# A change to a kernel

A Trainium2 kernel in Tile for eight cores. Each change is traced through the code before it is run; then its result is given, and at the end why.

## The inputs

From the reference program:

~~~python
kernel_name = 'mk_prb_d1_jaxref_r4_0970cb'
_drawn_inputs = setup_float32
def setup_float32(seed: int=0):
    np.random.seed(seed)
    _w = jnp.asarray
    def _L0_attn_setup():
        import jax, jax.numpy as jnp
        import numpy as np
        B, L, D = (2, 512, 256)
        H, HD = (16, 64)
        LD = 64
        key = jax.random.key(0)
        ks = jax.random.split(key, 6)
        s = lambda fan_in: 1.0 / np.sqrt(fan_in)
        x_bld = jax.random.normal(ks[0], (B, L, D), dtype=jnp.float32)
        Wq = jax.random.normal(ks[1], (D, H, HD), dtype=jnp.float32) * s(D)
        Wkv_down = jax.random.normal(ks[2], (D, LD), dtype=jnp.float32) * s(D)
        Wk_up = jax.random.normal(ks[3], (LD, H, HD), dtype=jnp.float32) * s(LD)
        Wv_up = jax.random.normal(ks[4], (LD, H, HD), dtype=jnp.float32) * s(LD)
        Wout = jax.random.normal(ks[5], (H, HD, D), dtype=jnp.float32) * s(H * HD)
        return {'x_bld': x_bld, 'Wq': Wq, 'Wkv_down': Wkv_down, 'Wk_up': Wk_up, 'Wv_up': Wv_up, 'Wout': Wout}
    _L0_attn_in = _L0_attn_setup()
    def _L0_ffn_setup():
        import jax, jax.numpy as jnp
        import numpy as np
        D_MODEL = 256
        key = jax.random.key(0)
        k_x, k_w, k_a1, k_a2 = jax.random.split(key, 4)
        x = jax.random.normal(k_x, (4, 512, D_MODEL), dtype=jnp.float32)
        weight = jax.random.normal(k_w, (D_MODEL, D_MODEL), dtype=jnp.float32) * 0.02
        aux_weight1 = jax.random.normal(k_a1, (D_MODEL, D_MODEL), dtype=jnp.float32) * 0.02
        aux_weight2 = jax.random.normal(k_a2, (D_MODEL, D_MODEL), dtype=jnp.float32) * 0.02
        bias = jnp.zeros((D_MODEL,), dtype=jnp.float32)
        return {'x': x, 'weight': weight, 'aux_weight1': aux_weight1, 'aux_weight2': aux_weight2, 'bias': bias}
    _L0_ffn_in = _L0_ffn_setup()
    _d = {'L0_attn_x_bld': _L0_attn_in['x_bld'], 'L0_attn_Wq': _L0_attn_in['Wq'], 'L0_attn_Wkv_down': _L0_attn_in['Wkv_down'], 'L0_attn_Wk_up': _L0_attn_in['Wk_up'], 'L0_attn_Wv_up': _L0_attn_in['Wv_up'], 'L0_attn_Wout': _L0_attn_in['Wout'], 'L0_ffn_weight': _L0_ffn_in['weight'], 'L0_ffn_aux_weight1': _L0_ffn_in['aux_weight1'], 'L0_ffn_aux_weight2': _L0_ffn_in['aux_weight2'], 'L0_ffn_bias': _L0_ffn_in['bias']}
    _x0 = _d['L0_attn_x_bld']
    _d['L0_attn_x_bld'] = jax.random.normal(jax.random.fold_in(jax.random.key(0), 1), (8, 1024, 256), dtype=_x0.dtype)
    del _x0
    return _d
def setup_float32(seed=0):
    import zlib
    import numpy as np
    out = dict(_drawn_inputs(seed))
    spreads = {'L0_ffn_bias': (0.0, 0.1)}
    factors = {}
    for name, (base, spread) in spreads.items():
        noise = np.random.default_rng([zlib.crc32(name.encode()), seed]).standard_normal(out[name].shape)
        drawn = base * np.exp(spread * noise) if base else spread * noise
        out[name] = jnp.asarray(drawn.astype(out[name].dtype))
    for name, factor in factors.items():
        out[name] = (out[name] * factor).astype(out[name].dtype)
    return out
def setup_inputs():
    return {k: jnp.asarray(v).astype(jnp.bfloat16) for k, v in setup_float32(0).items()}
~~~

## The kernel

This version passes the check below.

~~~python
import concourse.tile as tile
from concourse import bass, mybir
from concourse.libnrt import PhysicalAddress
from concourse.replica_groups import get_dma_mask_from_physical, logical_to_physical_core_id
BF = mybir.dt.bfloat16
F32 = mybir.dt.float32
ACT = mybir.ActivationFunctionType
ALU = mybir.AluOpType
ET = mybir.EngineType
NC = 4
ORDER = (3, 2, 1, 0)
LAST = ORDER[-1]
def input_shard_spec():
    return {"L0_attn_x_bld": (("core_a", "core_b", "hbm"), None, None)}
def kernel(tc, ins, outs):
    nc = tc.nc
    x = ins["L0_attn_x_bld"]
    out = outs[0]
    with (
        tc.sbuf_pool(name="const", bufs=1) as cp,
        tc.sbuf_pool(name="work", bufs=2) as wp,
        tc.sbuf_pool(name="pp", bufs=8) as pp,
        tc.psum_pool(name="ps", bufs=1) as sps,
        tc.psum_pool(name="po", bufs=1) as ops,
        tc.psum_pool(name="pm", bufs=1) as mps,
    ):
        msgs = [[2 * c, 2 * c + 1] for c in ORDER[:-1]] + [[2 * LAST], [2 * LAST + 1]]
        recv = [cp.tile([128, 8, len(m), 256], BF, name=f"recv{i}") for i, m in enumerate(msgs)]
        with tc.collective(replica_groups=[list(range(8))], shared_outs=[r[:] for r in recv], sems=NC + 1) as cc:
            with tc.manual_schedule(engines={ET.PE, ET.Activation, ET.DVE, ET.Pool}):
                body(tc, nc, cc, ins, x, out, recv, cp, wp, pp, sps, ops, mps)
def body(tc, nc, cc, ins, x, out, recv, cp, wp, pp, sps, ops, mps):
    warm = cp.tile([128, 512], BF, name="warm")
    nc.vector.memset(warm[:], 0.0)
    x_sb = cp.tile([128, 8, 256], BF, name="x_sb")
    xr = x[0].rearrange("(t p) d -> p t d", p=128)
    kw_sb = cp.tile([64, 1024], BF, name="kw_sb")
    wv_sb = cp.tile([64, 1024], BF, name="wv_sb")
    wq_sb = cp.tile([128, 2, 1024], BF, name="wq_sb")
    wqr = ins["L0_attn_Wq"].rearrange("(c p) h k -> p c (h k)", p=128)
    wd_sb = cp.tile([128, 2, 2, 64], BF, name="wd_sb")
    wdr = ins["L0_attn_Wkv_down"].rearrange("(c p) l -> p c l", p=128)
    wo_sb = cp.tile([128, 8, 256], BF, name="wo_sb")
    w1_sb = cp.tile([128, 2, 256], BF, name="w1_sb")
    w2_sb = cp.tile([128, 2, 256], BF, name="w2_sb")
    w3_sb = cp.tile([128, 2, 256], BF, name="w3_sb")
    bias_sb = cp.tile([128, 256], BF, name="bias_sb")
    ident = cp.tile([128, 128], BF, name="ident")
    def ld_x(i, eng):
        eng.dma_start(out=x_sb[:, 2 * i:2 * i + 2, :], in_=xr[:, 2 * i:2 * i + 2, :])
    ld_x(3, nc.sync)
    nc.scalar.dma_start(out=kw_sb[:], in_=ins["L0_attn_Wk_up"].rearrange("c h k -> c (h k)"))
    ld_x(0, nc.sync)
    nc.scalar.dma_start(out=wq_sb[:, :, 0:512], in_=wqr[:, :, 0:512])
    ld_x(1, nc.sync)
    nc.scalar.dma_start(out=wd_sb[:, :, 0, :], in_=wdr)
    ld_x(2, nc.sync)
    nc.sync.dma_start(out=wq_sb[:, :, 512:1024], in_=wqr[:, :, 512:1024])
    nc.sync.dma_start(out=wv_sb[:], in_=ins["L0_attn_Wv_up"].rearrange("c h k -> c (h k)"))
    nc.sync.dma_start(out=wo_sb[:], in_=ins["L0_attn_Wout"].rearrange("(j s) k o -> (s k) j o", s=2))
    nc.sync.dma_start(out=w1_sb[:], in_=ins["L0_ffn_weight"].rearrange("(c p) o -> p c o", p=128))
    nc.sync.dma_start(out=w2_sb[:], in_=ins["L0_ffn_aux_weight1"].rearrange("(c p) o -> p c o", p=128))
    nc.sync.dma_start(out=w3_sb[:], in_=ins["L0_ffn_aux_weight2"].rearrange("(c p) o -> p c o", p=128))
    nc.sync.dma_start(out=bias_sb[:], in_=ins["L0_ffn_bias"][None, :].to_broadcast([128, 256]))
    nhalf = cp.tile([128, 2], F32, name="nhalf")
    nc.gpsimd.memset(nhalf[:], -0.5)
    nc.gpsimd.memset(ident[:], 1.0)
    nc.gpsimd.affine_select(out=ident[:], in_=ident[:], pattern=[[-1, 128]], compare_op=ALU.is_equal,
                            fill=0.0, base=0, channel_multiplier=1)
    wkbd = cp.tile([128, 8, 128], BF, name="wkbd")
    wvbd = cp.tile([128, 8, 128], BF, name="wvbd")
    nc.vector.memset(wkbd[:], 0.0)
    nc.vector.memset(wvbd[:], 0.0)
    lat_aug = cp.tile([128, 8, 65], BF, name="lat_aug")
    nc.vector.memset(lat_aug[:, :, 64:65], 1.0)
    flip = [0]
    def stage(shape, dt):
        flip[0] += 1
        n = ("m", "s0", "o", "s1", "s2")[flip[0] % 5]
        return {"m": mps, "o": ops}.get(n, sps).tile(shape, dt, name=n)
    def stage2(shape, dt):
        flip[0] += 1
        return (mps, sps)[flip[0] % 2].tile(shape, dt, name=("m", "s2")[flip[0] % 2])
    def stage_m(shape, dt):
        return ops.tile(shape, dt, name="o")
    def misc(shape, dt):
        return mps.tile(shape, dt, name="m")
    st = cp.tile([128, 8, 6], F32, name="st")
    mv = cp.tile([128, 8, 2], F32, name="mv")
    rstd = cp.tile([128, 8, 1], F32, name="rstd")
    xn = cp.tile([128, 8, 256], BF, name="xn")
    xnT = cp.tile([128, 2, 1024], BF, name="xnT")
    def ln_stats(i):
        for t in (2 * i, 2 * i + 1):
            nc.vector.bn_stats(out=st[:, t, :], in_=x_sb[:, t, :])
            nc.vector.bn_aggr(out=mv[:, t, :], in_=st[:, t, :])
        t2 = slice(2 * i, 2 * i + 2)
        nc.gpsimd.tensor_scalar_add(rstd[:, t2, :], mv[:, t2, 1:2], 1e-5)
        nc.gpsimd.tensor_tensor(out=rstd[:, t2, :], in0=rstd[:, t2, :], in1=nhalf[:, :, None], op=ALU.pow)
    def ln_norm(i, eng):
        for t in (2 * i, 2 * i + 1):
            eng.tensor_scalar(out=xn[:, t, :], in0=x_sb[:, t, :], scalar1=mv[:, t, 0:1],
                              scalar2=rstd[:, t, :], op0=ALU.subtract, op1=ALU.mult)
    def evac(eng, out_, in_):
        if eng == "A":
            nc.scalar.copy(out=out_, in_=in_)
        else:
            nc.vector.tensor_copy(out=out_, in_=in_)
    def xn_t(i, alloc, eng):
        pt = alloc([128, 2, 2, 128], BF)
        for c in range(2):
            for k in range(2):
                nc.tensor.transpose(pt[:, c, k, :], xn[:, 2 * i + k, c * 128:(c + 1) * 128], ident[:])
        evac(eng, xnT[:, :, i * 256:(i + 1) * 256], pt[:].rearrange("p c k q -> p c (k q)"))
    wqT = cp.tile([128, 8, 2, 128], BF, name="wqT")
    wqk = cp.tile([128, 2, 8, 128], BF, name="wqk")
    wvo = cp.tile([128, 8, 256], BF, name="wvo")
    w12T = cp.tile([128, 2, 256], BF, name="w12T")
    w1T = cp.tile([128, 2, 256], BF, name="w1T")
    wf = cp.tile([128, 2, 256], BF, name="wf")
    xf = cp.tile([128, 8, 256], F32, name="xf")
    def kv_t(dst, src, alloc, engs):
        pt = alloc([128, 8, 64], BF)
        for j in range(8):
            nc.tensor.transpose(pt[:, j, :], src[:, j * 128:(j + 1) * 128], ident[0:64, 0:64])
        for a in range(2):
            for s in range(2):
                h = slice(s * 64, s * 64 + 64)
                evac(engs[a], dst[h, 4 * a:4 * a + 4, h], pt[h, 4 * a:4 * a + 4, :])
    def wq_t(jj, alloc, eng):
        pt = alloc([128, 2, 2, 128], BF)
        for k in range(2):
            for c in range(2):
                nc.tensor.transpose(pt[:, k, c, :], wq_sb[:, c, (2 * jj + k) * 128:(2 * jj + k + 1) * 128], ident[:])
        evac(eng, wqT[:, 2 * jj:2 * jj + 2].rearrange("p a b c -> p (a b c)"), pt[:].rearrange("p a b c -> p (a b c)"))
    def wqk_mm(half, c, alloc, eng):
        pw = alloc([128, 4, 128], F32)
        for i in range(4):
            j = 4 * half + i
            nc.tensor.matmul(pw[:, i, :], lhsT=wqT[:, j, c, :], rhs=wkbd[:, j, :], start=True, stop=True)
        evac(eng, wqk[:, c, 4 * half:4 * half + 4, :], pw[:])
    latT = cp.tile([128, 1024], BF, name="latT")
    def lat(i, alloc, engs):
        pl = alloc([128, 384], F32)
        q = slice(i * 256, i * 256 + 256)
        for c in range(2):
            nc.tensor.matmul(pl[:, 0:256], lhsT=wd_sb[:, c, :, :].rearrange("p a l -> p (a l)"),
                             rhs=xnT[:, c, q], start=(c == 0), stop=(c == 1))
        for k in range(2):
            t = 2 * i + k
            for c in range(2):
                nc.tensor.matmul(pl[:, 256 + 64 * k:320 + 64 * k], lhsT=xnT[:, c, t * 128:(t + 1) * 128],
                                 rhs=wd_sb[:, c, 0, :], start=(c == 0), stop=(c == 1))
        evac(engs[0], latT[:, q], pl[:, 0:256])
        evac(engs[1], lat_aug[:, 2 * i:2 * i + 2, 0:64], pl[:, 256:384].rearrange("p (a b) -> p a b", a=2))
    def wvo_mm(i, eng="D"):
        pw = misc([128, 2, 256], F32)
        for k in range(2):
            nc.tensor.matmul(pw[:, k, :], lhsT=wvbd[:, 2 * i + k, :], rhs=wo_sb[:, 2 * i + k, :], start=True, stop=True)
        evac(eng, wvo[:, 2 * i:2 * i + 2], pw[:])
    def w1_t():
        pt = misc([128, 2, 2, 128], BF)
        for c in range(2):
            for k in range(2):
                nc.tensor.transpose(pt[:, k, c, :], w1_sb[:, c, k * 128:(k + 1) * 128], ident[:])
        nc.vector.tensor_copy(out=w1T[:].rearrange("p a b -> p (a b)"), in_=pt[:].rearrange("p a b c -> p (a b c)"))
    def wf_mm(dst, lh, rh):
        pw = misc([128, 2, 256], F32)
        for m in range(2):
            for c in range(2):
                nc.tensor.matmul(pw[:, m, :], lhsT=lh[:, c, m * 128:(m + 1) * 128], rhs=rh[:, c, :],
                                 start=(c == 0), stop=(c == 1))
        nc.vector.tensor_copy(out=dst[:], in_=pw[:])
    hbs = {}
    def ffn_a(i):
        pf = misc([128, 2, 256], F32)
        for k in range(2):
            for c in range(2):
                t = 2 * i + k
                nc.tensor.matmul(pf[:, k, :], lhsT=xnT[:, c, t * 128:(t + 1) * 128], rhs=wf[:, c, :],
                                 start=(c == 0), stop=(c == 1))
        hbs[i] = wp.tile([128, 2, 256], F32, name="hb")
        nc.vector.tensor_add(hbs[i][:], pf[:], bias_sb[:, None, :].to_broadcast([128, 2, 256]))
    def ffn_b(i):
        nc.scalar.activation(out=hbs[i][:], in_=hbs[i][:], func=ACT.Tanh)
        nc.gpsimd.tensor_add(xf[:, 2 * i:2 * i + 2, :], hbs[i][:], x_sb[:, 2 * i:2 * i + 2, :])
    qT = cp.tile([128, NC, 8, 256], BF, name="qT")
    def qproj2(c, j, eng="D", alloc=misc):
        pq = alloc([128, 2, 256], F32)
        for i in range(2):
            for k in range(2):
                nc.tensor.matmul(pq[:, i, :], lhsT=wqk[:, k, j + i, :], rhs=xnT[:, k, c * 256:(c + 1) * 256],
                                 start=(k == 0), stop=(k == 1))
        evac(eng, qT[:, c, j:j + 2, :], pq[:])
    def qproj(c, j, pq):
        for k in range(2):
            nc.tensor.matmul(pq, lhsT=wqk[:, k, j, :], rhs=xnT[:, k, c * 256:(c + 1) * 256],
                             start=(k == 0), stop=(k == 1))
        return lambda: nc.vector.tensor_copy(out=qT[:, c, j, :], in_=pq)
    rall = cp.tile([128, NC, 8, 2, 2], F32, name="rall")
    outt = cp.tile([128, NC, 2, 256], BF, name="outt")
    ons = {c: cp.tile([128, 2, 8, 128], BF, name=f"on{c}") for c in range(NC)}
    oTs = {c: cp.tile([128, 8, 256], BF, name=f"oT{c}") for c in range(NC)}
    def y_half(c, qb):
        py = misc([128, 256], F32)
        for j in range(8):
            nc.tensor.matmul(py[:], lhsT=oTs[c][:, j, qb * 128:(qb + 1) * 128], rhs=wvo[:, j, :],
                             start=(j == 0), stop=(j == 7))
        nc.vector.tensor_add(outt[:, c, qb], py[:], xf[:, 2 * c + qb, :])
    def send(ci, c, tt):
        lo, hi = tt[0] - 2 * c, tt[-1] - 2 * c + 1
        for arm in tc.SwitchCoreId([ET.Pool, ET.SP], n=128):
            me = arm.logical % 8
            base = arm.logical - me
            dst = logical_to_physical_core_id(base, arm.node_id_4)
            dpa = PhysicalAddress.from_phys(dst, node_id=arm.node_id_4)
            if me == 0:
                orr = out.rearrange("b (t p) d -> p b t d", p=128)
                nc.sync.dma_start(out=orr[:, 0, tt[0]:tt[-1] + 1, :], in_=outt[:, c, lo:hi])
            else:
                mask = get_dma_mask_from_physical(arm.pa.phys, dst)
                cc.remote_dma(recv[ci][:, me], outt[:, c, lo:hi], remote_sem=cc.sems[ci],
                              pid=dpa.pnc, routing_id=dpa.rid, dma_engine_mask=mask)
    def receive(ci, tt, engs):
        for arm in tc.SwitchCoreId([ET.Pool, ET.SP, ET.Activation], n=128):
            me = arm.logical % 8
            base = arm.logical - me
            dst = logical_to_physical_core_id(base, arm.node_id_4)
            if me == 0:
                cc.wait_entry_barrier(synchronizes=[recv[ci][:]])
                inc = 0
                for r in range(1, 8):
                    p = logical_to_physical_core_id(base + r, arm.node_id_4)
                    inc += bin(get_dma_mask_from_physical(p, dst)).count("1")
                cc.wait_inc(cc.sems[ci], inc, acquire=[recv[ci][:]])
                orr = out.rearrange("b (t p) d -> p b t d", p=128)
                for i, t in enumerate(tt):
                    engs[i].dma_start(out=orr[:, 1:8, t, :], in_=recv[ci][:, 1:8, i, :])
    sflip = [0]
    def s_part(c, j, g):
        sflip[0] += 1
        n = sflip[0] % (2 if c == LAST else 3)
        sp = sps.tile([128, 2, 512], F32, name=f"s{n}")
        pt = pp.tile([128, 2, 512], BF, name="pt")
        if g < c:
            blocks = [(2 * g, 0, 0), (2 * g + 1, 256, 0)]
            w = 512
        else:
            blocks = [(2 * c, 0, 0), (2 * c + 1, 256, 128)]
            w = 384
        for kb, col, q0 in blocks:
            for s in range(2):
                h = slice(s * 64, s * 64 + 64)
                nc.tensor.matmul(sp[:, s, col:col + 256 - q0], lhsT=latT[h, kb * 128:(kb + 1) * 128],
                                 rhs=qT[h, c, j, q0:256], start=True, stop=True)
        nc.scalar.activation(out=pt[:, :, 0:w], in_=sp[:, :, 0:w], func=ACT.Exp, scale=0.125)
        if g == c:
            v = pt[:].rearrange("p s (b q) -> p s b q", b=2)[:, :, :, 0:128]
            nc.gpsimd.affine_select(out=v, in_=v, pattern=[[0, 2], [0, 2], [1, 128]], compare_op=ALU.is_ge,
                                    fill=0.0, base=0, channel_multiplier=-1)
        return pt, blocks
    pos = {}
    seen = {}
    def pv_part(c, j, pt, blocks):
        first = (c, j) not in pos
        if first:
            pos[c, j] = (misc if c == LAST and j % 2 else stage_m)([128, 2, 2, 65], F32)
            seen[c, j] = 0
        po = pos[c, j]
        for kb, col, q0 in blocks:
            for qb in range(q0 // 128, 2):
                for s in range(2):
                    o = col + qb * 128 - q0
                    nc.tensor.matmul(po[:, qb, s, :], lhsT=pt[:, s, o:o + 128], rhs=lat_aug[:, kb, :],
                                     start=first, stop=True, skip_group_check=True)
                    first = False
        seen[c, j] += 1
        if seen[c, j] == c + 1:
            nc.vector.reciprocal(out=rall[:, c, j], in_=po[:, :, :, 64])
            nc.vector.tensor_mul(ons[c][:, :, j, :].rearrange("p b (s k) -> p b s k", s=2), po[:, :, :, 0:64],
                                 rall[:, c, j][:, :, :, None].to_broadcast([128, 2, 2, 64]))
            return True
        return False
    def tr(items, extra=()):
        pt = misc([128, 2, 2, 256], BF)
        for i, (c, j) in enumerate(items):
            for qb in range(2):
                nc.tensor.transpose(pt[:, 0, i, qb * 128:(qb + 1) * 128], ons[c][:, qb, j, :], ident[:])
        ev = [f(pt[:, 1].bitcast(F32).rearrange("p a b -> p (a b)")) for f in extra]
        for i, (c, j) in enumerate(items):
            nc.vector.tensor_copy(out=oTs[c][:, j, :], in_=pt[:, 0, i, :])
        for e in ev:
            e()
    ws = sps.tile([128, 2, 512], F32, name="s2")
    for _ in range(6):
        nc.tensor.matmul(ws[:, 0, :], lhsT=warm[:, 0:128], rhs=warm[:], start=True, stop=True)
    def dummy(n):
        pd = mps.tile([128, 256], F32, name="m")
        for _ in range(n):
            nc.tensor.matmul(pd[:], lhsT=warm[:, 0:128], rhs=warm[:, 0:256], start=True, stop=True)
    ln_stats(3)
    kv_t(wkbd, kw_sb, stage, "AA")
    wq_t(0, stage, "A")
    wq_t(1, stage, "A")
    ln_stats(0)
    nc.gpsimd.tensor_copy(out=wd_sb[:, :, 1, :], in_=wd_sb[:, :, 0, :])
    ln_norm(3, nc.vector)
    xn_t(3, stage, "A")
    ln_stats(1)
    wqk_mm(0, 0, stage, "A")
    wqk_mm(0, 1, stage, "A")
    ln_norm(0, nc.vector)
    xn_t(0, stage, "A")
    ln_stats(2)
    lat(3, stage, "DD")
    qproj2(3, 0, "A", stage)
    ln_norm(1, nc.vector)
    lat(0, stage, "DD")
    xn_t(1, stage, "A")
    ln_norm(2, nc.vector)
    G = []
    for c in ORDER:
        for j in range(8):
            G += [(c, j, g) for g in [c] + list(range(c))]
    B = [G[i:i + 2] for i in range(0, len(G), 2)]
    nb = len(B)
    start = {c: min(b for b in range(nb) if any(g[0] == c for g in B[b])) for c in ORDER}
    fill = {}
    def L(f, *a):
        return lambda *b: f(*a, *b)
    PRE, MID, POST = 0, 1, 2
    ext = {}
    def put(b, pos, f):
        fill.setdefault((b, pos), []).append(f)
    def place(slots, fs):
        n = len(slots)
        for i, f in enumerate(fs):
            put(*slots[(i * n) // len(fs)], f)
    c1, c2, c3 = (start[c] for c in ORDER[1:])
    put(0, POST, L(lat, 1, misc, "DD"))
    put(0, POST, L(xn_t, 2, stage_m, "D"))
    put(0, POST, L(lat, 2, misc, "DD"))
    put(0, POST, L(wq_t, 2, stage_m, "D"))
    put(1, PRE, L(wq_t, 3, misc, "D"))
    put(1, PRE, L(qproj2, 3, 2, "D", stage_m))
    put(1, POST, L(wqk_mm, 1, 0, misc, "D"))
    put(2, PRE, L(wqk_mm, 1, 1, misc, "D"))
    put(3, POST, L(qproj2, 3, 4))
    put(4, PRE, L(qproj2, 3, 6))
    for k in range(NC - 1):
        for j in range(8):
            ext[ORDER[k], j] = L(qproj, ORDER[k + 1], j)
    place([(b, PRE) for b in range(6, c1 + 1, 2)][:6],
          [L(kv_t, wvbd, wv_sb, misc, "DD"), L(w1_t), L(wvo_mm, 0), L(wf_mm, w12T, w2_sb, w1T), L(wvo_mm, 1),
           L(wf_mm, wf, w12T, w3_sb)])
    sl = [(c1, PRE)]
    for b in range(c1, c2, 3):
        sl += [(b + 1, POST), (b + 2, MID)]
    place(sl, [L(wvo_mm, 2), L(wvo_mm, 3), L(ffn_a, 3), L(ffn_a, 2), L(y_half, 3, 0), L(y_half, 3, 1),
               L(ffn_a, 1), L(ffn_a, 0)])
    for i, d in ((3, 4), (2, 6), (1, 11), (0, 13)):
        put(c1 + d, POST, L(ffn_b, i))
    put(c2 + 2, POST, L(y_half, 2, 0))
    put(c2 + 4, POST, L(y_half, 2, 1))
    put(c3 + 2, MID, L(y_half, 1, 0))
    put(c3 + 3, MID, L(y_half, 1, 1))
    for k, b in ((0, c2), (1, c2 + 7), (2, c3 + 4)):
        c = ORDER[k]
        put(b, POST, L(send, k, c, (2 * c, 2 * c + 1)))
    for k, b in ((0, c2 + 3), (1, c3 + 3), (2, c3 + 5)):
        c = ORDER[k]
        put(b, POST, L(receive, k, (2 * c, 2 * c + 1), (nc.sync, nc.sync)))
    ylast = {}
    def tail_tile():
        if 0 not in ylast:
            ylast[0] = sps.tile([128, 2, 512], F32, name="s2")
        return ylast[0]
    def y_last(j):
        py = tail_tile()[:, 0, :].rearrange("p (b d) -> p b d", b=2)
        for qb in range(2):
            nc.tensor.matmul(py[:, qb, :], lhsT=oTs[LAST][:, j, qb * 128:(qb + 1) * 128], rhs=wvo[:, j, :],
                             start=(j == 0 and qb == 0), stop=(j == 7), skip_group_check=True)
    tsl = [0]
    def tr_last(items):
        pt = tail_tile()[:, 1, :].bitcast(BF)
        for (c, j) in items:
            o = 256 * (tsl[0] % 4)
            tsl[0] += 1
            for qb in range(2):
                nc.tensor.transpose(pt[:, o + qb * 128:o + (qb + 1) * 128], ons[c][:, qb, j, :], ident[:])
            nc.vector.tensor_copy(out=oTs[c][:, j, :], in_=pt[:, o:o + 256])
    pend = {}
    done, older, ys = [], [], []
    b = 0
    while b < nb or pend or done or older or ys:
        if b < nb:
            pend[b] = [(g, s_part(*g)) for g in B[b]]
        pv = sorted(pend.pop(b - 1, []), key=lambda z: (z[0][1], z[0][2] == z[0][0]))
        if b > nb:
            older, done = older + done, []
        last = older and older[0][0] == LAST
        if older and not last:
            tr(older, [ext[d] for d in older if d in ext])
        for j in ys:
            y_last(j)
        ys = []
        for f in fill.pop((b, PRE), []):
            f()
        new = []
        for i in range(2):
            if i < len(pv):
                (g, (pt, blocks)) = pv[i]
                if pv_part(g[0], g[1], pt, blocks):
                    new.append(g[:2])
            if i == 0:
                if last:
                    tr_last(older)
                    ys = [j for (c, j) in older]
                for f in fill.pop((b, MID), []):
                    f()
        done, older = new, done
        for f in fill.pop((b, POST), []):
            f()
        b += 1
    assert not fill, fill
    c = LAST
    for qb in range(2):
        nc.vector.tensor_add(outt[:, c, qb], tail_tile()[:, 0, 256 * qb:256 * qb + 256], xf[:, 2 * c + qb, :])
        send(NC - 1 + qb, c, (2 * c + qb,))
    receive(NC - 1, (2 * c,), (nc.sync,))
    receive(NC, (2 * c + 1,), (nc.scalar,))
~~~

## The check

Each version is built for the chip and then run in the instruction-level simulator with its race detector on. The run must end, and the outputs must be finite and agree with the reference within bounds. A version can fail by a data race, a semaphore race, a deadlock, NaN or inf, wrong values, a read of memory that it has not written, or a refusal by the build. The simulator fills memory that was never written with NaN and refuses most reads of bytes that still belong to an earlier tile. Tile gives a tile its slot at its first write; tiles of one tag take their slots in the order in which the code first writes them, while other ready work may be reordered; a deadlock over slots is found when the kernel is built.

## Change 1, to the kernel above

~~~diff
--- before.py
+++ after.py
@@ -78,13 +78,9 @@
         flip[0] += 1
         n = ("m", "s0", "o", "s1", "s2")[flip[0] % 5]
         return {"m": mps, "o": ops}.get(n, sps).tile(shape, dt, name=n)
-    def stage2(shape, dt):
-        flip[0] += 1
-        return (mps, sps)[flip[0] % 2].tile(shape, dt, name=("m", "s2")[flip[0] % 2])
-    def stage_m(shape, dt):
-        return ops.tile(shape, dt, name="o")
+    bank = ["m"]
     def misc(shape, dt):
-        return mps.tile(shape, dt, name="m")
+        return {"m": mps, "o": ops}[bank[0]].tile(shape, dt, name=bank[0])
     st = cp.tile([128, 8, 6], F32, name="st")
     mv = cp.tile([128, 8, 2], F32, name="mv")
     rstd = cp.tile([128, 8, 1], F32, name="rstd")
@@ -185,18 +181,13 @@
         nc.scalar.activation(out=hbs[i][:], in_=hbs[i][:], func=ACT.Tanh)
         nc.gpsimd.tensor_add(xf[:, 2 * i:2 * i + 2, :], hbs[i][:], x_sb[:, 2 * i:2 * i + 2, :])
     qT = cp.tile([128, NC, 8, 256], BF, name="qT")
-    def qproj2(c, j, eng="D", alloc=misc):
+    def qproj(c, j, eng="D", alloc=misc):
         pq = alloc([128, 2, 256], F32)
         for i in range(2):
             for k in range(2):
                 nc.tensor.matmul(pq[:, i, :], lhsT=wqk[:, k, j + i, :], rhs=xnT[:, k, c * 256:(c + 1) * 256],
                                  start=(k == 0), stop=(k == 1))
         evac(eng, qT[:, c, j:j + 2, :], pq[:])
-    def qproj(c, j, pq):
-        for k in range(2):
-            nc.tensor.matmul(pq, lhsT=wqk[:, k, j, :], rhs=xnT[:, k, c * 256:(c + 1) * 256],
-                             start=(k == 0), stop=(k == 1))
-        return lambda: nc.vector.tensor_copy(out=qT[:, c, j, :], in_=pq)
     rall = cp.tile([128, NC, 8, 2, 2], F32, name="rall")
     outt = cp.tile([128, NC, 2, 256], BF, name="outt")
     ons = {c: cp.tile([128, 2, 8, 128], BF, name=f"on{c}") for c in range(NC)}
@@ -236,10 +227,7 @@
                 orr = out.rearrange("b (t p) d -> p b t d", p=128)
                 for i, t in enumerate(tt):
                     engs[i].dma_start(out=orr[:, 1:8, t, :], in_=recv[ci][:, 1:8, i, :])
-    sflip = [0]
-    def s_part(c, j, g):
-        sflip[0] += 1
-        n = sflip[0] % (2 if c == LAST else 3)
+    def s_part(c, j, g, n):
         sp = sps.tile([128, 2, 512], F32, name=f"s{n}")
         pt = pp.tile([128, 2, 512], BF, name="pt")
         if g < c:
@@ -264,7 +252,7 @@
     def pv_part(c, j, pt, blocks):
         first = (c, j) not in pos
         if first:
-            pos[c, j] = (misc if c == LAST and j % 2 else stage_m)([128, 2, 2, 65], F32)
+            pos[c, j] = misc([128, 2, 2, 65], F32)
             seen[c, j] = 0
         po = pos[c, j]
         for kb, col, q0 in blocks:
@@ -281,16 +269,11 @@
                                  rall[:, c, j][:, :, :, None].to_broadcast([128, 2, 2, 64]))
             return True
         return False
-    def tr(items, extra=()):
-        pt = misc([128, 2, 2, 256], BF)
-        for i, (c, j) in enumerate(items):
-            for qb in range(2):
-                nc.tensor.transpose(pt[:, 0, i, qb * 128:(qb + 1) * 128], ons[c][:, qb, j, :], ident[:])
-        ev = [f(pt[:, 1].bitcast(F32).rearrange("p a b -> p (a b)")) for f in extra]
-        for i, (c, j) in enumerate(items):
-            nc.vector.tensor_copy(out=oTs[c][:, j, :], in_=pt[:, 0, i, :])
-        for e in ev:
-            e()
+    def tr(c, j):
+        pt = misc([128, 256], BF)
+        for qb in range(2):
+            nc.tensor.transpose(pt[:, qb * 128:(qb + 1) * 128], ons[c][:, qb, j, :], ident[:])
+        nc.vector.tensor_copy(out=oTs[c][:, j, :], in_=pt[:])
     ws = sps.tile([128, 2, 512], F32, name="s2")
     for _ in range(6):
         nc.tensor.matmul(ws[:, 0, :], lhsT=warm[:, 0:128], rhs=warm[:], start=True, stop=True)
@@ -313,63 +296,11 @@
     xn_t(0, stage, "A")
     ln_stats(2)
     lat(3, stage, "DD")
-    qproj2(3, 0, "A", stage)
+    qproj(3, 0, "A", stage)
     ln_norm(1, nc.vector)
     lat(0, stage, "DD")
     xn_t(1, stage, "A")
     ln_norm(2, nc.vector)
-    G = []
-    for c in ORDER:
-        for j in range(8):
-            G += [(c, j, g) for g in [c] + list(range(c))]
-    B = [G[i:i + 2] for i in range(0, len(G), 2)]
-    nb = len(B)
-    start = {c: min(b for b in range(nb) if any(g[0] == c for g in B[b])) for c in ORDER}
-    fill = {}
-    def L(f, *a):
-        return lambda *b: f(*a, *b)
-    PRE, MID, POST = 0, 1, 2
-    ext = {}
-    def put(b, pos, f):
-        fill.setdefault((b, pos), []).append(f)
-    def place(slots, fs):
-        n = len(slots)
-        for i, f in enumerate(fs):
-            put(*slots[(i * n) // len(fs)], f)
-    c1, c2, c3 = (start[c] for c in ORDER[1:])
-    put(0, POST, L(lat, 1, misc, "DD"))
-    put(0, POST, L(xn_t, 2, stage_m, "D"))
-    put(0, POST, L(lat, 2, misc, "DD"))
-    put(0, POST, L(wq_t, 2, stage_m, "D"))
-    put(1, PRE, L(wq_t, 3, misc, "D"))
-    put(1, PRE, L(qproj2, 3, 2, "D", stage_m))
-    put(1, POST, L(wqk_mm, 1, 0, misc, "D"))
-    put(2, PRE, L(wqk_mm, 1, 1, misc, "D"))
-    put(3, POST, L(qproj2, 3, 4))
-    put(4, PRE, L(qproj2, 3, 6))
-    for k in range(NC - 1):
-        for j in range(8):
-            ext[ORDER[k], j] = L(qproj, ORDER[k + 1], j)
-    place([(b, PRE) for b in range(6, c1 + 1, 2)][:6],
-          [L(kv_t, wvbd, wv_sb, misc, "DD"), L(w1_t), L(wvo_mm, 0), L(wf_mm, w12T, w2_sb, w1T), L(wvo_mm, 1),
-           L(wf_mm, wf, w12T, w3_sb)])
-    sl = [(c1, PRE)]
-    for b in range(c1, c2, 3):
-        sl += [(b + 1, POST), (b + 2, MID)]
-    place(sl, [L(wvo_mm, 2), L(wvo_mm, 3), L(ffn_a, 3), L(ffn_a, 2), L(y_half, 3, 0), L(y_half, 3, 1),
-               L(ffn_a, 1), L(ffn_a, 0)])
-    for i, d in ((3, 4), (2, 6), (1, 11), (0, 13)):
-        put(c1 + d, POST, L(ffn_b, i))
-    put(c2 + 2, POST, L(y_half, 2, 0))
-    put(c2 + 4, POST, L(y_half, 2, 1))
-    put(c3 + 2, MID, L(y_half, 1, 0))
-    put(c3 + 3, MID, L(y_half, 1, 1))
-    for k, b in ((0, c2), (1, c2 + 7), (2, c3 + 4)):
-        c = ORDER[k]
-        put(b, POST, L(send, k, c, (2 * c, 2 * c + 1)))
-    for k, b in ((0, c2 + 3), (1, c3 + 3), (2, c3 + 5)):
-        c = ORDER[k]
-        put(b, POST, L(receive, k, (2 * c, 2 * c + 1), (nc.sync, nc.sync)))
     ylast = {}
     def tail_tile():
         if 0 not in ylast:
@@ -389,40 +320,177 @@
             for qb in range(2):
                 nc.tensor.transpose(pt[:, o + qb * 128:o + (qb + 1) * 128], ons[c][:, qb, j, :], ident[:])
             nc.vector.tensor_copy(out=oTs[c][:, j, :], in_=pt[:, o:o + 256])
-    pend = {}
-    done, older, ys = [], [], []
-    b = 0
-    while b < nb or pend or done or older or ys:
-        if b < nb:
-            pend[b] = [(g, s_part(*g)) for g in B[b]]
-        pv = sorted(pend.pop(b - 1, []), key=lambda z: (z[0][1], z[0][2] == z[0][0]))
-        if b > nb:
-            older, done = older + done, []
-        last = older and older[0][0] == LAST
-        if older and not last:
-            tr(older, [ext[d] for d in older if d in ext])
-        for j in ys:
-            y_last(j)
-        ys = []
-        for f in fill.pop((b, PRE), []):
-            f()
-        new = []
-        for i in range(2):
-            if i < len(pv):
-                (g, (pt, blocks)) = pv[i]
-                if pv_part(g[0], g[1], pt, blocks):
-                    new.append(g[:2])
-            if i == 0:
-                if last:
-                    tr_last(older)
-                    ys = [j for (c, j) in older]
-                for f in fill.pop((b, MID), []):
-                    f()
-        done, older = new, done
-        for f in fill.pop((b, POST), []):
-            f()
-        b += 1
-    assert not fill, fill
+    G = []
+    for c in ORDER:
+        for j in range(8):
+            G += [(c, j, g) for g in [c] + list(range(c))]
+    B = [G[i:i + 2] for i in range(0, len(G), 2)]
+    nb = len(B)
+    start = {c: min(b for b in range(nb) if any(g[0] == c for g in B[b])) for c in ORDER}
+    X2PE, PE2X, SW, COL = 0.16, 0.20, 0.217, 0.000513
+    T = {"pe": 9.2, "A": 9.2, "D": 9.8, "Pool": 9.2}
+    rdy = {("q", ORDER[0], 0): 9.2, ("q", ORDER[0], 1): 9.2, ("lat", 3): 9.2, ("lat", 0): 9.8, "xn1": 9.8, "xn3": 9.0,
+           "xn0": 9.0, "wq0": 9.0, "wo": 10.0, "w1": 10.5}
+    free = {"o": 9.2, "m": 9.2, 0: 9.2, 1: 9.2, 2: 9.2}
+    fillers = []
+    def F(name, cols, f, deps, evs, outs, deadline=99):
+        fillers.append(dict(name=name, cost=cols * COL, f=f, deps=deps, evs=evs, outs=outs, dl=deadline))
+    def L(f, *a):
+        return lambda: f(*a)
+    def q_fill(c, j, dl):
+        F(f"q{c}{j}", 1024, L(qproj, c, j), [f"xn{c}", "wqk%d" % (j // 4)] if j >= 4 else [f"xn{c}"], [("D", 0.6)],
+          [("q", c, j), ("q", c, j + 1)], dl)
+    def lat_fill(i):
+        F(f"lat{i}", 768, L(lat, i, misc, "DD"), [f"xn{i}"], [("D", 0.331), ("D", 0.2)], [("lat", i)], 0)
+    c1, c2, c3 = (start[c] for c in ORDER[1:])
+    lat_fill(1)
+    F("xn2", 512, L(xn_t, 2, misc, "D"), [], [("D", 0.331)], ["xn2"], 0)
+    lat_fill(2)
+    F("wqt2", 512, L(wq_t, 2, misc, "D"), [], [("D", 0.331)], ["wqt2"], 2)
+    q_fill(ORDER[0], 2, 2)
+    F("wqt3", 512, L(wq_t, 3, misc, "D"), [], [("D", 0.331)], ["wqt3"], 3)
+    F("wqk10", 512, L(wqk_mm, 1, 0, misc, "D"), ["wqt2", "wqt3"], [("D", 0.598)], ["wqk10"], 4)
+    F("wqk11", 512, L(wqk_mm, 1, 1, misc, "D"), ["wqt2", "wqt3"], [("D", 0.598)], ["wqk1"], 5)
+    q_fill(ORDER[0], 4, 6)
+    q_fill(ORDER[0], 6, 8)
+    F("kvt", 1300, L(kv_t, wvbd, wv_sb, misc, "DD"), ["wo"], [("D", 0.8)], ["wvbd"], 12)
+    F("w1t", 512, L(w1_t), ["w1"], [("D", 0.331)], ["w1T"])
+    F("wvo0", 512, L(wvo_mm, 0), ["wvbd"], [("D", 0.598)], ["wvo0"])
+    F("w12", 1024, L(wf_mm, w12T, w2_sb, w1T), ["w1T"], [("D", 0.598)], ["w12"])
+    F("wvo1", 512, L(wvo_mm, 1), ["wvbd"], [("D", 0.598)], ["wvo1"])
+    F("wf", 1024, L(wf_mm, wf, w12T, w3_sb), ["w12"], [("D", 0.598)], ["wf"])
+    F("wvo2", 512, L(wvo_mm, 2), ["wvbd"], [("D", 0.598)], ["wvo2"])
+    F("wvo3", 512, L(wvo_mm, 3), ["wvbd"], [("D", 0.598)], ["wvo"])
+    for k, j in enumerate((0, 2, 4, 6)):
+        q_fill(ORDER[1], j, c1 + k)
+    for i in ORDER:
+        F(f"ffn{i}", 1024, L(ffn_a, i), ["wf", f"xn{i}"], [("D", 0.598)], [("hb", i)])
+    for n in range(1, NC):
+        if n > 1:
+            for k, j in enumerate((0, 2, 4, 6)):
+                q_fill(ORDER[n], j, start[ORDER[n]] - 3 + k)
+        c = ORDER[n - 1]
+        for qb in range(2):
+            F(f"y{c}{qb}", 2048, L(y_half, c, qb), ["wvo", ("xf", c)] + [("oT", c, j) for j in range(8)],
+              [("D", 0.335)], [("y", c, qb)], start[ORDER[n]] + 4 if n < NC - 1 else 99)
+    def run_evs(pe_end, evs, outs):
+        t = pe_end
+        for e, us in evs:
+            T[e] = max(T[e], pe_end + PE2X) + us
+            t = max(t, T[e])
+        for o in outs:
+            rdy[o] = t
+        return t
+    pvq, nextS = [], 0
+    trq, yq = [], []
+    hbq = list(ORDER)
+    sendq = [(k, ORDER[k]) for k in range(NC - 1)]
+    recvq = []
+    left = {}
+    def housekeeping():
+        if hbq:
+            i = hbq[0]
+            if ("hb", i) in rdy and rdy["hb", i] + 0.3 <= T["A"]:
+                hbq.pop(0)
+                ffn_b(i)
+                T["A"] += 0.52
+                T["Pool"] = max(T["Pool"], T["A"] + 0.18) + 1.1
+                rdy["xf", i] = T["Pool"]
+        if sendq:
+            k, c = sendq[0]
+            if all(("y", c, qb) in rdy and rdy["y", c, qb] + 0.3 <= T["pe"] for qb in range(2)):
+                sendq.pop(0)
+                send(k, c, (2 * c, 2 * c + 1))
+                recvq.append((T["pe"] + 4.5, k, c))
+        if recvq and recvq[0][0] <= T["pe"]:
+            _, k, c = recvq.pop(0)
+            receive(k, (2 * c, 2 * c + 1), (nc.sync, nc.sync))
+    while nextS < nb or pvq or trq or yq or fillers:
+        housekeeping()
+        pe = T["pe"]
+        cand = []
+        if nextS < nb:
+            gs = B[nextS]
+            need = [("q", g[0], g[1]) for g in gs] + [("lat", g[2]) for g in gs]
+            slots = [0, 1] if gs[0][0] == LAST else [0, 1, 2]
+            slots = sorted(slots, key=lambda n: free[n])[:len(gs)]
+            if all(n in rdy for n in need):
+                st = max([pe] + [rdy[n] + X2PE for n in need] + [free[slots[0]] + X2PE, free[slots[-1]] + X2PE - 0.37])
+                cand.append((st - 0.35, 0, st, "S", slots))
+        bk = min(("o", "m"), key=lambda n: free[n])
+        bt = free[bk] + X2PE
+        if pvq:
+            g, pt, blocks, ready = pvq[0]
+            st = max(pe, ready + X2PE, bt if g[:2] not in pos else 0)
+            cand.append((st - 0.15, 1, st, "PV", None))
+        if trq:
+            c, j = trq[0]
+            st = max(pe, rdy["on", c, j] + X2PE, bt if c != LAST else 0)
+            cand.append((st - (0.3 if c == LAST else 0.1), 2, st, "T", None))
+        if yq and "wvo" in rdy:
+            st = max(pe, rdy["oT", LAST, yq[0]] + X2PE, (free[2] + X2PE) if 0 not in ylast else 0)
+            cand.append((st - 0.05, 3, st, "Y", None))
+        for f in fillers:
+            if all(d in rdy for d in f["deps"]):
+                st = max([pe, bt] + [rdy[d] + X2PE for d in f["deps"]])
+                bonus = 1.5 if f["dl"] <= nextS else 0.0
+                cand.append((st - bonus, 4, st, "F", f))
+                break
+        if not cand:
+            raise RuntimeError("scheduler is stuck")
+        _, _, st, kind, arg = min(cand, key=lambda z: z[:3])
+        if kind == "S":
+            t = st + SW / 2
+            for g, n in zip(gs, arg):
+                pt, blocks = s_part(*g, n)
+                diag = g[2] == g[0]
+                t = max(t, free[n] + X2PE) + (0.197 if diag else 0.262)
+                T["A"] = max(T["A"], t + PE2X) + (0.691 if diag else 0.904)
+                free[n] = T["A"]
+                ready = T["A"]
+                if diag:
+                    T["Pool"] = max(T["Pool"], T["A"] + 0.18) + 0.58
+                    ready = T["Pool"]
+                pvq.append((g, pt, blocks, ready))
+            pvq.sort(key=lambda z: (ORDER.index(z[0][0]), z[0][1], z[0][2] == z[0][0]))
+            T["pe"] = t + SW / 2
+            nextS += 1
+        elif kind == "PV":
+            g, pt, blocks, ready = pvq.pop(0)
+            if g[:2] not in pos:
+                bank[0] = bk
+                left[g[:2]] = bk
+                free[bk] = 1e9
+            T["pe"] = st + (0.2 if g[2] == g[0] else 0.266)
+            if pv_part(g[0], g[1], pt, blocks):
+                t = run_evs(T["pe"], [("D", 0.22), ("D", 0.335)], [("on",) + g[:2]])
+                free[left[g[:2]]] = t
+                trq.append(g[:2])
+        elif kind == "T":
+            c, j = trq.pop(0)
+            T["pe"] = st + 0.132
+            if c == LAST:
+                tr_last([(c, j)])
+                yq.append(j)
+            else:
+                bank[0] = bk
+                tr(c, j)
+            t = run_evs(T["pe"], [("D", 0.198)], [("oT", c, j)])
+            if c != LAST:
+                free[bk] = t
+        elif kind == "Y":
+            y_last(yq.pop(0))
+            T["pe"] = st + 0.263
+        else:
+            fillers.remove(arg)
+            bank[0] = bk
+            arg["f"]()
+            T["pe"] = st + arg["cost"]
+            free[bk] = run_evs(T["pe"], arg["evs"], arg["outs"])
+    while sendq or recvq or hbq:
+        T["pe"] += 1.0
+        T["A"] = max(T["A"], T["pe"])
+        housekeeping()
     c = LAST
     for qb in range(2):
         nc.vector.tensor_add(outt[:, c, qb], tail_tile()[:, 0, 256 * qb:256 * qb + 256], xf[:, 2 * c + qb, :])
~~~

### Trace

1. Hunks in order.
 - `stage2` and `stage_m` go. `misc` now takes tag "m" or "o" from `bank[0]`.
 - `qproj2` becomes `qproj`; the old `qproj` into a shared tile goes.
 - `s_part` takes slot `n` from its caller, tags s0 to s2.
 - `pv_part` always allocates through `misc`.
 - `tr` handles one (c, j) in a [128, 256] BF tile.
 - The table of batches and its loop are replaced by a Python list scheduler with modelled times `T`, `rdy` and `free`. It emits S, PV, T, Y and fillers, and `housekeeping` emits `ffn_b`, `send` and `receive`.

2. PSUM space. Tags s0, s1 and s2 hold [128, 2, 512] F32, 4096 bytes or two banks each; "o" and "m" hold one bank each. That is 6 + 2 = 8 banks, all of PSUM. The largest `misc` tile, [128, 2, 256] F32, is 2048 bytes, exactly one bank. The sum fits.

3. Names. The loop assigns `st`, which is also the stats tile that `ln_stats` closes over. Is `ln_stats` called afterwards? Its calls, 3, 0, 1 and 2, all stand before the loop, so the rebinding harms nothing. `start` is passed to matmuls only as a keyword. `L` now takes no late arguments, and every filler is called as `arg["f"]()`. `qproj(3, 0, "A", stage)` matches its new signature.

4. Producers before readers. The prologue makes xnT 3, 0 and 1, lat 3 and 0, q(3, 0) with j 0 and 1, and wqk half 0; `rdy` names these, and "wo" and "w1" for weight loads. Batch 0 is [(3,0,3), (3,0,0)] and needs lat 3 and 0. Batch 1 is [(3,0,1), (3,0,2)] and needs lat 1 and 2. Those come from `lat_fill(1)`, then "xn2", then `lat_fill(2)` with dep xn2. S is a candidate only when `all(n in rdy for n in need)`, so it cannot be emitted early.

5. Partial deps. "wqk1" is announced by wqk11 only; could wqk10 be missing? Both have deps wqt2 and wqt3, and the filler loop takes the first ready entry and breaks, so wqk10 is emitted first. Similarly "wvo" is announced by wvo3, but wvo0, wvo1 and wvo2 share the dep wvbd and stand earlier. The chain w1T, w12, wf is linked dep by dep. `y_half` waits for "wvo", ("xf", c) and all eight ("oT", c, j). Every read has its writer earlier in the text.

6. Banks o and m, one buffer each. If a tile opened in the bank of an unfinished `po`, its write would wait for PV matmuls emitted later on PE: a deadlock. On opening, `free[bk] = 1e9`, so `min(("o", "m"), ...)` yields the other bank for fillers and `tr`, whose instructions are all emitted at once. Can two `po` be open? For c=3, two batches cover one j. For c=2 the batches are [(2,0,2),(2,0,0)], [(2,0,1),(2,1,2)], [(2,1,0),(2,1,1)]. The sort by (c, j, diagonal last) gives (0,1) and (0,2) before (1,2), and S pushes j in order, so j=0 closes before j=1 opens. For c=0 each PV opens and closes in one call. Only one is ever open.

7. Accumulation. The first matmul of a (c, j) has `start=first`; the rest accumulate or overwrite. The Trainium skill's PSUM page says that a first matmul clears the bits of the whole bank in its quadrants, so later ones overwrite fresh columns and add to written ones. For (2,1), PV may begin with the diagonal: blocks (4,0,0) and (5,256,128). Columns for qb=0 and qb=1 are then written, and later blocks add. No other matmul enters that bank while it is open, so order does not alter the sums beyond rounding.

8. s tags. `s_part` emits matmuls and exp together, so a slot never awaits a later instruction of the text. A batch takes two distinct slots. `tail_tile` takes s2 at the first LAST transpose; batches number 16 + 12 + 8 + 4 = 40 with no mixed c, so all S using slot 2 are already emitted, and LAST uses [0, 1]. Y's j=0 comes first because trq and yq are FIFO, so its start flag clears the y bank first. The transposes lie in the tile's other bank.

9. pt, 8 buffers. Could nine be open before the oldest PV is emitted? S needs modelled slots with `free[n] = T["A"]`, and a pair costs about 1.4 to 1.8 on ACT against about 0.6 to 0.75 on PE. PE thus has slack for a PV pair of about 0.5, and PV's modelled start is at the earliest its exp's end plus 0.16, plus 0.18 + 0.58 for a diagonal. The queue reaches six in the first batches, against eight buffers. Overdue fillers, with bonus 1.5, delay S too. Even a ninth would only make its exp wait until PE met a full s slot. No cycle appears.

10. hb, 2 buffers. ffn_a runs 3, 2, 1, 0. The third needs hb of 3 released, hence `ffn_b(3)`, which housekeeping emits once rdy + 0.3 ≤ `T["A"]`. With ffn3 at t0, PE ends at t0 + 0.525 and hb is ready near t0 + 1.32. With both banks free, ffn1 can be chosen for about t0 + 1.48, and `ffn_b(3)` needs `T["A"]` ≥ t0 + 1.62. ACT's queue normally runs further ahead of PE than that. If it did not, the DVE add would wait for a tanh slightly later in ACT's order; a cycle would need an intervening exp that depends on blocked DVE work. S inputs are made well beforehand except near a phase start, so this remains the thinnest margin rather than a shown failure.

11. "scheduler is stuck". Could candidates be empty? q fillers depend only on xn and wqk1, and a blocked y does not hold them back, since the loop scans on. The last y fillers need oT from emitted T and xf from hb long finished with `T["A"]` far on. None found.

12. Sends and receives. sendq keeps order 0, 1, 2; each waits for both y halves; receives follow in order on the same `cc.sems[ci]` with the same computed count. The closing loop drains sendq, recvq and hbq before the final adds, so xf for c=0 is written by then. Core 0 alone waits for arrivals from other cores, and their sends do not wait for its receives in the printed lines.

13. Weighing. Engines are those used before; order, bank choice and the grouping and tiles of `qproj` and `tr` change. The riskiest new access is the reuse of banks o and m around an open `po`, closed by `free[bk] = 1e9`. Second is the hb rotation, covered by housekeeping before each choice. The forecast is a pass, with residual risk in a slot deadlock.

Verdict before the run: it passes the check (chance of passing: 79 in 100).

### Result

The version deadlocked.

~~~text
concourse.bass_interp.DeadlockException: Deadlock detected!
Tile hb_1394 (needed by I-1395, InstTensorTensor from kernel.py::179) is waiting for a slot of tag 'hb' (without tag= or offset=, a tile's tag is its name) of pool 'work' (bufs=2); all of that tag's slots are held by hb_1376, hb_1387.
Tile o_1403 (needed by I-1404, InstMatmult from kernel.py::188) is waiting for a slot of tag 'o' (without tag= or offset=, a tile's tag is its name) of pool 'po' (bufs=1); all of that tag's slots are held by o_1389.
If the tiles on a line above must be live at the same time, raise bufs= for their tag or give some of them another tag.
Core 0, ins I-1402, InstTensorTensor from kernel.py::179 deadlocked waiting for instruction I-1395, InstTensorTensor from kernel.py::179 to start in instruction I-1402
Core 0, ins I-1405, InstMatmult from kernel.py::188 deadlocked waiting for instruction I-1404, InstMatmult from kernel.py::188 to start in instruction I-1405
Core 0, ins I-1406, InstMatmult from kernel.py::188 deadlocked waiting for instruction I-1405, InstMatmult from kernel.py::188 to start in instruction I-1406
Core 0, ins I-1408, InstTensorCopy from kernel.py::104 deadlocked waiting for instruction I-1405, InstMatmult from kernel.py::188 to complete in instruction I-1408
Core 0, ins I-1408, InstTensorCopy from kernel.py::104 deadlocked waiting for instruction I-1407, InstMatmult from kernel.py::188 to complete in instruction I-1408
Core 0, ins I-1408, InstTensorCopy from kernel.py::104 deadlocked waiting for instruction I-1402, InstTensorTensor from kernel.py::179 to start in instruction I-1408
Core 0, ins I-1411, InstMatmult from kernel.py::188 deadlocked waiting for instruction I-1410, Ins
~~~

## Trying a fix

Step 10 names the fault: hb_1376 and hb_1387 hold `bufs=2`, so hb_1394's add I-1395 waits; unread o_1389 then stops o_1403's I-1404 and PE. A later exp likely precedes `ffn_b(3)`. A repair must order emission; step 9's `pt` margin equally rests on modelled time.

~~~diff
--- before.py
+++ after.py
@@ -365,5 +365,6 @@
         q_fill(ORDER[1], j, c1 + k)
     for i in ORDER:
-        F(f"ffn{i}", 1024, L(ffn_a, i), ["wf", f"xn{i}"], [("D", 0.598)], [("hb", i)])
+        F(f"ffn{i}", 1024, L(ffn_a, i), ["wf", f"xn{i}"] + ([("xf", i + 2)] if i + 2 < NC else []),
+          [("D", 0.598)], [("hb", i)])
     for n in range(1, NC):
         if n > 1:
@@ -410,5 +411,5 @@
         pe = T["pe"]
         cand = []
-        if nextS < nb:
+        if nextS < nb and len(pvq) <= 6:
             gs = B[nextS]
             need = [("q", g[0], g[1]) for g in gs] + [("lat", g[2]) for g in gs]
~~~

`ffn_a(1)` and `ffn_a(0)` now become candidates only after `ffn_b(3)` and `ffn_b(2)` have been emitted, so both readers of the old hb precede its reuse. At most eight `pt` tiles are unconsumed, and a full queue always offers PV. No space is added. The new risk is "scheduler is stuck" if `T["A"]` stops before a needed tanh, but many score batches remain, so that is unlikely. A hidden race in the new order remains possible. Chance of passing: 83 in 100.

The patched version passed the check.

The run confirms that the two hunks together pass the check; the patched version was not run on a chip. The `("xf", i + 2)` hunk cures the fault and gives up choosing `ffn_a(1)` and `ffn_a(0)` early. "A repair must order emission" is too strong: four 'hb' buffers would also remove the wait. The message breaks off before it names an instruction on ACT, so the exp ahead of `ffn_b(3)` is inferred: the loop gives ACT only exps and tanhs until then, and with no blocked exp in front the tanh would run and the slot would come free. Neither hunk was tested alone; that the first one removes the reported wait is read from the code.

## Why change 1 failed

Tile's rule, which the message shows at work, decides the case: a tile waits at its first write until a slot of its tag is released, so that release has to be reachable without the waiting write. `rdy["hb", i] + 0.3 <= T["A"]` compares modelled times and knows nothing of the two slots. The kernel before the change also had two 'hb' buffers, but its fixed table put `ffn_b(3)` at batch 20, ahead of `ffn_a(1)` at 24, and `ffn_b(2)` at 22, ahead of `ffn_a(0)` at 26.

On a chip. The build stops while the instructions are being ordered, so no program exists and nothing reaches a chip.

The trace in hindsight. Step 10 reached the right buffer and let it go. It answered its own doubt with "S inputs are made well beforehand except near a phase start". It overlooked the score matmuls themselves: they sit in PE's order behind a filler that waits for a bank which the blocked DVE add must release. It also assumed that ACT "normally runs further ahead", although `T["A"]` stands still through a run of fillers. Both were readable in the printed scheduler, and the step's own 1.48 against 1.62 showed that the third `ffn_a` could be chosen first.

Step 13's "covered by housekeeping before each choice" is therefore false.

Step 9 also reasons wrongly. A ninth exp waiting for `pt` while PE meets a full s slot ahead of the oldest PV would be a deadlock, not a harmless wait; no run showed that case. The patched version excludes it: `len(pvq) <= 6` before a pair of scores leaves at most 8 entries queued, against 8 buffers.

To carry over. When a modelled clock replaces fixed placement of instructions, check for each tag that, when all its slots are held, the release of one of the tiles that hold them is emitted before the write that needs a slot. If it is not, follow the blocked write through every in-order engine, PE included, back to that release.
